# A change to a kernel

A Trainium2 kernel in Tile. Each change is traced through the code before it is run; then its result is given, and at the end why.

## The inputs

From the reference program:

~~~python
kernel_name = 'mk_adaln_ffn_d1_seqx_r2_fff9f0'
~~~

The reference program's inputs, by name, type and shape:

~~~text
x: float32 [4, 1024, 512]
cond_256: float32 [4, 128]
L0_cond_q_right: float32 [4, 128]
L0_cond_spectral_gate: float32 [1, 1, 1, 128]
L0_ffn_gate_w: float32 [8, 512]
L0_ffn_fc1_w: float32 [8, 2048, 512]
L0_ffn_fc1_b: float32 [8, 1, 2048]
L0_ffn_fc2_w: float32 [8, 2048, 512]
L0_ffn_fc2_b: float32 [8, 1, 512]
~~~

## The kernel

This version passes the check below.

~~~python
from contextlib import ExitStack
import concourse.bass as bass
import concourse.tile as tile
from concourse import mybir
from concourse.masks import make_identity, make_upper_triangular
from concourse._compat import with_exitstack
F32 = mybir.dt.float32
BF16 = mybir.dt.bfloat16
I32 = mybir.dt.int32
AF = mybir.ActivationFunctionType
ALU = mybir.AluOpType
AX = mybir.AxisListType
PSUM = bass.MemoryType.PSUM
P = 128
D = 512
NJ = 4
E = 8
K = 2
H = 2048
N = 4096
NT = N // P
CAP = K * (N // E)
NS = E * CAP // P
HALF = 512
PER = HALF // P
NG = 4
HG = H // NG
HB = HG // 2
NHC = H // P
DB = D // 2
EPS = 1e-8
SIGN_L = ((1, -1, -1, -1), (1, 1, -1, 1), (1, 1, 1, -1), (1, -1, 1, 1))
SIGN_R = ((1, 1, 1, 1), (-1, 1, -1, 1), (-1, 1, 1, -1), (-1, -1, 1, 1))
@with_exitstack
def kernel_body(
    ctx: ExitStack,
    tc: tile.TileContext,
    x: bass.AP,
    xt: bass.AP,
    quat: bass.AP,
    gw: bass.AP,
    b1: bass.AP,
    w1: bass.AP,
    w2: bass.AP,
    b2: bass.AP,
    out: bass.AP,
):
    nc = tc.nc
    V = nc.vector
    const = ctx.enter_context(tc.tile_pool(name="const", bufs=1))
    wpool = ctx.enter_context(tc.tile_pool(name="wpool", bufs=2))
    wsum = ctx.enter_context(tc.tile_pool(name="wsum", bufs=1))
    dram = ctx.enter_context(tc.tile_pool(name="dram", bufs=1, space=bass.MemoryType.DRAM))
    choice = dram.tile([N, 4], F32, name="choice")
    q_sb = const.tile([P, 9], F32, name="q_sb")
    gw_sb = const.tile([P, NJ, E], F32, name="gw_sb")
    b1_sb = const.tile([P, E, NHC], F32, name="b1_sb")
    nc.scalar.dma_start(q_sb, quat)
    nc.scalar.dma_start(gw_sb, gw)
    nc.scalar.dma_start(b1_sb, b1)
    ident = const.tile([P, P], F32, name="ident")
    make_identity(nc, ident)
    M = const.tile([P, NJ, NJ], F32, name="M")
    slot_tok = const.tile([P, NS], I32, name="slot_tok")
    slot_add = const.tile([P, NS], I32, name="slot_add")
    def load_w1(k):
        e, g = divmod(k, NG)
        w = wpool.tile([P, 2, 2, 2, HB], F32, tag="w1", name=f"w1_{k}")
        nc.sync.dma_start(w, w1[e, g])
        return w
    def load_w2(k):
        e, g = divmod(k, NG)
        w = wpool.tile([P, 2, 2, D], F32, tag="w2", name=f"w2_{k}")
        nc.sync.dma_start(
            w, w2[e, g * HG : (g + 1) * HG, :].rearrange("(a c p) d -> p a c d", p=P, c=2)
        )
        return w
    def sums(pool, tag, k, shape, b11, b12, b21, b22, minus=False):
        t = [pool.tile(shape, F32, tag=f"{tag}{i}", name=f"{tag}{i}_{k}") for i in range(4)]
        G = nc.gpsimd
        steps = [
            lambda: G.tensor_tensor(t[0], b12, b11, ALU.subtract),
            lambda: G.tensor_tensor(t[1], b22, t[0], ALU.subtract),
            lambda: G.tensor_tensor(t[2], *((b12, b22) if minus else (b22, b12)), ALU.subtract),
            lambda: G.tensor_tensor(t[3], b21, t[1], ALU.subtract),
        ]
        return [b11, b21, b22, t[3], t[0], t[1], t[2]], steps
    def left1(k, w):
        s = [wsum.tile([P, 2, HB], F32, tag=f"s{i}", name=f"s{i}_{k}") for i in range(4)]
        G = nc.gpsimd
        steps = [
            lambda: G.tensor_tensor(s[0], w[:, 1, 0], w[:, 1, 1], ALU.add),
            lambda: G.tensor_tensor(s[1], s[0], w[:, 0, 0], ALU.subtract),
            lambda: G.tensor_tensor(s[2], w[:, 0, 0], w[:, 1, 0], ALU.subtract),
            lambda: G.tensor_tensor(s[3], w[:, 0, 1], s[1], ALU.subtract),
        ]
        return [w[:, 0, 0], w[:, 0, 1], s[3], w[:, 1, 1], s[0], s[1], s[2]], steps
    def right2(k, w):
        return sums(
            wsum,
            "t",
            k,
            [P, 2, DB],
            w[:, 0, :, :DB],
            w[:, 0, :, DB:],
            w[:, 1, :, :DB],
            w[:, 1, :, DB:],
            minus=True,
        )
    with ExitStack() as rctx:
        rp = rctx.enter_context(tc.tile_pool(name="rp", bufs=1))
        xp = rctx.enter_context(tc.tile_pool(name="xp", bufs=3))
        oh = rctx.enter_context(tc.tile_pool(name="oh", bufs=2))
        rps = rctx.enter_context(tc.tile_pool(name="rps", bufs=1, space=PSUM))
        upper = rp.tile([P, P], BF16, name="upper")
        make_upper_triangular(nc, upper, 1.0, diag=False)
        ones = rp.tile([P, P], BF16, name="ones")
        nc.gpsimd.memset(ones, 1.0)
        def iota(shape, pattern, base, mult, name):
            i = rp.tile(shape, I32, name=name + "_i")
            nc.gpsimd.iota(i, pattern=pattern, base=base, channel_multiplier=mult)
            f = rp.tile(shape, F32, name=name)
            V.tensor_copy(f, i)
            return f
        lane = iota([P, P], [[1, P]], 0, 0, "lane")
        part = iota([P, 1], [[1, 1]], 0, 1, "part")
        rev = iota([P, E], [[-1, E]], E, 0, "rev")
        blk0 = iota([P, E], [[CAP // P, E]], 0, 0, "blk0")
        tno = iota([P, K, NT], [[0, K], [1, NT]], 0, 0, "tno")
        place = iota([P, CAP // P], [[P, CAP // P]], 0, 1, "place")
        qs = q_sb[:, 0:8].rearrange("p (s c) -> p s c", s=2)
        sq = rp.tile([P, 2, NJ], F32, name="sq")
        V.tensor_tensor(sq, qs, qs, ALU.mult)
        ss = rp.tile([P, 2], F32, name="ss")
        V.tensor_reduce(ss, sq, AX.X, ALU.add)
        V.tensor_scalar(ss, ss, EPS, None, ALU.add)
        rt = rp.tile([P, 2], F32, name="rt")
        nc.scalar.activation(rt, ss, AF.Sqrt)
        rr = rp.tile([P, 2], F32, name="rr")
        V.reciprocal(rr, rt)
        rt2 = rp.tile([P, 2], F32, name="rt2")
        V.tensor_tensor(rt2, ss, rr, ALU.mult)
        V.tensor_tensor(rt2, rt2, rt, ALU.add)
        V.tensor_scalar(rt2, rt2, 0.5, None, ALU.mult)
        V.reciprocal(rr, rt2)
        qn = rp.tile([P, 2, NJ], F32, name="qn")
        V.tensor_tensor(qn, qs, rr.unsqueeze(2).to_broadcast([P, 2, NJ]), ALU.mult)
        L = rp.tile([P, NJ, NJ], F32, name="L")
        R = rp.tile([P, NJ, NJ], F32, name="R")
        for i in range(NJ):
            for k in range(NJ):
                c = i ^ k
                V.tensor_scalar(
                    L[:, i, k : k + 1], qn[:, 0, c : c + 1], float(SIGN_L[i][k]), None, ALU.mult
                )
                V.tensor_scalar(
                    R[:, i, k : k + 1],
                    qn[:, 1, c : c + 1],
                    q_sb[:, 8:9],
                    float(SIGN_R[i][k]),
                    ALU.mult,
                    ALU.mult,
                )
        for k in range(NJ):
            left = L[:, :, k : k + 1].to_broadcast([P, NJ, NJ])
            right = R[:, k : k + 1, :].to_broadcast([P, NJ, NJ])
            if k == 0:
                V.tensor_tensor(M, left, right, ALU.mult)
            else:
                t = rp.tile([P, NJ, NJ], F32, tag="mt", name=f"mt{k}")
                V.tensor_tensor(t, left, right, ALU.mult)
                V.tensor_tensor(M, M, t, ALU.add)
        G = rp.tile([P, NJ, E], F32, name="G")
        for i in range(NJ):
            left = M[:, i, :].unsqueeze(2).to_broadcast([P, NJ, E])
            right = gw_sb[:, i : i + 1, :].to_broadcast([P, NJ, E])
            if i == 0:
                V.tensor_tensor(G, left, right, ALU.mult)
            else:
                t = rp.tile([P, NJ, E], F32, tag="gt", name=f"gt{i}")
                V.tensor_tensor(t, left, right, ALU.mult)
                V.tensor_tensor(G, G, t, ALU.add)
        lg_ps = rps.tile([P, NT, E], F32, name="lg_ps")
        per = 512 // P
        for b in range(N // 512):
            xb = xp.tile([P, NJ, 512], F32, tag="xb", name=f"xb{b}")
            nc.sync.dma_start(xb, xt[b])
            for tt in range(per):
                for j in range(NJ):
                    nc.tensor.matmul(
                        lg_ps[:, b * per + tt, :],
                        lhsT=xb[:, j, tt * P : (tt + 1) * P],
                        rhs=G[:, j, :],
                        start=(j == 0),
                        stop=(j == NJ - 1),
                    )
        w1_next, w2_next = load_w1(0), load_w2(0)
        left_next, steps = left1(0, w1_next)
        right_next, more = right2(0, w2_next)
        for f in [*steps, *more]:
            f()
        nc.sync.dma_start(out, x)
        TE = [P, NT, E]
        def over_e(a):
            return a.unsqueeze(2).to_broadcast(TE)
        mx = rp.tile([P, NT], F32, name="mx")
        V.tensor_reduce(mx, lg_ps, AX.X, ALU.max)
        sc = rp.tile(TE, F32, name="sc")
        V.tensor_tensor(sc, lg_ps, over_e(mx), ALU.subtract)
        nc.scalar.activation(sc, sc, AF.Exp)
        sm = rp.tile([P, NT], F32, name="sm")
        V.tensor_reduce(sm, sc, AX.X, ALU.add)
        V.reciprocal(sm, sm)
        V.tensor_tensor(sc, sc, over_e(sm), ALU.mult)
        mask = rp.tile([P, K, NT, E], BF16, name="mask")
        picked = rp.tile([P, NT, 4], F32, name="picked")
        top = rp.tile([P, K, NT], F32, name="top")
        revb = rev.unsqueeze(1).to_broadcast(TE)
        for j in range(K):
            V.tensor_reduce(top[:, j, :], sc, AX.X, ALU.max)
            eq = rp.tile(TE, F32, tag="eq", name=f"eq{j}")
            V.tensor_tensor(eq, sc, over_e(top[:, j, :]), ALU.is_equal)
            V.tensor_tensor(eq, eq, revb, ALU.mult)
            first = rp.tile([P, NT], F32, tag="first", name=f"first{j}")
            V.tensor_reduce(first, eq, AX.X, ALU.max)
            V.tensor_tensor(mask[:, j], revb, over_e(first), ALU.is_equal)
            nc.gpsimd.tensor_copy(picked[:, :, 2 + j], first)
            if j == 0:
                V.scalar_tensor_tensor(
                    sc.rearrange("p t e -> p (t e)"),
                    mask[:, j].rearrange("p t e -> p (t e)"),
                    -2.0,
                    sc.rearrange("p t e -> p (t e)"),
                    ALU.mult,
                    ALU.add,
                )
        den = rp.tile([P, NT], F32, name="den")
        V.tensor_tensor(den, top[:, 0, :], top[:, 1, :], ALU.add)
        V.reciprocal(den, den)
        for j in range(K):
            nc.gpsimd.tensor_tensor(picked[:, :, j], top[:, j, :], den, ALU.mult)
        nc.gpsimd.dma_start(choice.rearrange("(t p) c -> p t c", p=P), picked)
        KT = K * NT
        mask_f = mask.rearrange("p k t e -> p (k t e)")
        pre_ps = rps.tile([P, KT, E], F32, name="pre_ps")
        tot_ps = rps.tile([P, KT, E], F32, name="tot_ps")
        nc.tensor.matmul(
            tot_ps.rearrange("p n e -> p (n e)"), lhsT=ones, rhs=mask_f, start=True, stop=True
        )
        nc.tensor.matmul(
            pre_ps.rearrange("p n e -> p (n e)"), lhsT=upper, rhs=mask_f, start=True, stop=True
        )
        cum = rp.tile([P, KT, E], F32, tag="cum", bufs=2, name="cum0")
        V.memset(cum[:, 0:1, :], 0.0)
        V.tensor_copy(cum[:, 1:, :], tot_ps[:, : KT - 1, :])
        s = 1
        while s < KT:
            nxt = rp.tile([P, KT, E], F32, tag="cum", bufs=2, name=f"cum{s}")
            V.tensor_copy(nxt[:, :s, :], cum[:, :s, :])
            V.tensor_tensor(nxt[:, s:, :], cum[:, s:, :], cum[:, : KT - s, :], ALU.add)
            cum = nxt
            s *= 2
        count = rp.tile([P, E], F32, name="count")
        V.tensor_tensor(count, cum[:, KT - 1, :], tot_ps[:, KT - 1, :], ALU.add)
        rank = rp.tile([P, KT, E], F32, name="rank")
        V.tensor_tensor(rank, cum, pre_ps, ALU.add)
        mask_n = mask.rearrange("p k t e -> p (k t) e")
        V.tensor_tensor(rank, rank, mask_n, ALU.mult)
        loc = rp.tile([P, KT], F32, name="loc")
        V.tensor_reduce(loc, rank, AX.X, ALU.add)
        V.tensor_tensor(
            rank, mask_n, blk0.unsqueeze(1).to_broadcast([P, KT, E]), ALU.mult
        )
        hi = rp.tile([P, KT], F32, name="hi")
        V.tensor_reduce(hi, rank, AX.X, ALU.add)
        valid = rp.tile([P, KT], F32, name="valid")
        V.tensor_scalar(valid, loc, float(CAP), None, ALU.is_lt)
        loc_i = rp.tile([P, KT], I32, name="loc_i")
        V.tensor_copy(loc_i, loc)
        V.tensor_scalar(loc_i, loc_i, P - 1, None, ALU.bitwise_and)
        lo = rp.tile([P, KT], F32, name="lo")
        V.tensor_copy(lo, loc_i)
        up = rp.tile([P, KT], F32, name="up")
        V.tensor_tensor(up, loc, lo, ALU.subtract)
        V.scalar_tensor_tensor(hi, up, 1.0 / P, hi, ALU.mult, ALU.add)
        V.tensor_scalar(up, valid, -1000.0, 1000.0, ALU.mult, ALU.add)
        V.tensor_tensor(hi, hi, up, ALU.add)
        tok_ps = rps.tile([P, 2, NS], F32, name="tok_ps")
        CH = 16
        tno_f = tno.rearrange("p k t -> p (k t)")
        for c in range(KT // CH):
            cs = slice(c * CH, (c + 1) * CH)
            A = oh.tile([P, CH, P], BF16, tag="A", name=f"A{c}")
            V.tensor_tensor(
                A,
                lane.unsqueeze(1).to_broadcast([P, CH, P]),
                lo[:, cs].unsqueeze(2).to_broadcast([P, CH, P]),
                ALU.is_equal,
            )
            B = oh.tile([P, CH, NS], BF16, tag="B", name=f"B{c}")
            V.tensor_tensor(
                B,
                lane[:, :NS].unsqueeze(1).to_broadcast([P, CH, NS]),
                hi[:, cs].unsqueeze(2).to_broadcast([P, CH, NS]),
                ALU.is_equal,
            )
            W = oh.tile([P, CH, 2, NS], BF16, tag="W", name=f"W{c}")
            V.tensor_scalar(W[:, :, 0, :], B, part, None, ALU.mult)
            V.tensor_tensor(
                W[:, :, 1, :],
                B,
                tno_f[:, cs].unsqueeze(2).to_broadcast([P, CH, NS]),
                ALU.mult,
            )
            for i in range(CH):
                n = c * CH + i
                nc.tensor.matmul(
                    tok_ps.rearrange("p a s -> p (a s)"),
                    lhsT=A[:, i, :],
                    rhs=W[:, i].rearrange("p a s -> p (a s)"),
                    start=(n == 0),
                    stop=(n == KT - 1),
                )
        tok = rp.tile([P, 2, NS], F32, name="tok")
        V.tensor_copy(tok, tok_ps)
        tokf = rp.tile([P, NS], F32, name="tokf")
        V.scalar_tensor_tensor(tokf, tok[:, 1, :], float(P), tok[:, 0, :], ALU.mult, ALU.add)
        V.tensor_scalar(tokf, tokf, float(N - 1), None, ALU.min)
        V.tensor_copy(slot_tok, tokf)
        SE = [P, E, CAP // P]
        empty = rp.tile(SE, F32, name="empty")
        V.tensor_tensor(
            empty,
            place.unsqueeze(1).to_broadcast(SE),
            count.unsqueeze(2).to_broadcast(SE),
            ALU.is_ge,
        )
        use = rp.tile([P, NS], F32, name="use")
        V.scalar_tensor_tensor(
            use, empty.rearrange("p e s -> p (e s)"), float(N), tokf, ALU.mult, ALU.add
        )
        V.tensor_copy(slot_add, use)
    hp = ctx.enter_context(tc.tile_pool(name="hp", bufs=2))
    up = ctx.enter_context(tc.tile_pool(name="up", bufs=2))
    rp2 = ctx.enter_context(tc.tile_pool(name="rp2", bufs=1))
    vp = ctx.enter_context(tc.tile_pool(name="vp", bufs=3))
    xdp = ctx.enter_context(tc.tile_pool(name="xdp", bufs=2))
    xtp = ctx.enter_context(tc.tile_pool(name="xtp", bufs=1))
    xgp = ctx.enter_context(tc.tile_pool(name="xgp", bufs=4))
    op = ctx.enter_context(tc.tile_pool(name="op", bufs=2))
    ap = ctx.enter_context(tc.tile_pool(name="ap", bufs=1))
    sp = ctx.enter_context(tc.tile_pool(name="sp", bufs=2))
    ps_x = ctx.enter_context(tc.tile_pool(name="ps_x", bufs=1, space=PSUM))
    ps_1 = ctx.enter_context(tc.tile_pool(name="ps_1", bufs=2, space=PSUM))
    ps_2 = ctx.enter_context(tc.tile_pool(name="ps_2", bufs=3, space=PSUM))
    SLOTS = CAP // P
    NK = E * NG
    LAG = 2
    def gather(e, tiles, src, tag):
        out_tiles = []
        for st in tiles:
            t = xgp.tile([P, D], F32, tag=tag, name=f"{tag}_{e}_{st}")
            s = e * SLOTS + st
            nc.gpsimd.indirect_dma_start(
                out=t,
                out_offset=None,
                in_=src,
                in_offset=bass.IndirectOffsetOnAxis(ap=slot_tok[:, s : s + 1], axis=0),
            )
            out_tiles.append(t)
        return out_tiles
    def weights(e):
        c = sp.tile([P, SLOTS, 4], F32, tag="c", name=f"c_{e}")
        for st in range(SLOTS):
            s = e * SLOTS + st
            nc.gpsimd.indirect_dma_start(
                out=c[:, st, :],
                out_offset=None,
                in_=choice,
                in_offset=bass.IndirectOffsetOnAxis(ap=slot_tok[:, s : s + 1], axis=0),
            )
        mine = sp.tile([P, SLOTS, K], F32, tag="mine", name=f"mine_{e}")
        V.tensor_scalar(mine, c[:, :, K:], float(E - e), None, ALU.is_equal)
        V.tensor_tensor(mine, mine, c[:, :, :K], ALU.mult)
        w = sp.tile([P, SLOTS], F32, tag="w", name=f"w_{e}")
        V.tensor_reduce(w, mine, AX.X, ALU.add)
        return w
    class Slots:
        def __init__(self, e):
            self.e = e
            self.a = xdp.tile([P, NJ, HALF], F32, tag="xa", name=f"xa_{e}")
            self.c = xtp.tile([P, 2, HALF], F32, tag="xc", name=f"xc_{e}")
            self.b = xdp.tile([P, 2, HALF], F32, tag="xb", name=f"xb_{e}")
            self.xg = {}
        def gather(self, half):
            self.xg[half] = gather(
                self.e, range(half * PER, (half + 1) * PER), x, "xg"
            )
        def of(self, half, i):
            return self.a[:, i] if half == 0 else (self.c[:, i] if i < 2 else self.b[:, i - 2])
        def transposed(self, half, j, pool, tag):
            t = pool.tile([P, HALF], F32, tag=tag, name=f"xps_{self.e}_{half}_{j}")
            for st in range(PER):
                nc.tensor.transpose(
                    t[:, st * P : (st + 1) * P],
                    self.xg[half][st][:, j * P : (j + 1) * P],
                    ident,
                )
            return t
        def add(self, half, i, j, t):
            to = self.of(half, i)
            if j == 0:
                nc.scalar.activation(to, t, AF.Copy, scale=M[:, i, 0:1])
            else:
                V.scalar_tensor_tensor(to, t, M[:, i, j : j + 1], to, ALU.mult, ALU.add)
        def factors(self):
            return sums(
                xtp,
                "x",
                self.e,
                [P, 2, HALF],
                self.a[:, :2],
                self.c,
                self.a[:, 2:],
                self.b,
            )
    background = []
    def turn():
        if background:
            background.pop(0)()
    def product1(out, m, factors, n, first):
        for c in range(2):
            nc.tensor.matmul(
                out[:, m],
                lhsT=factors[0][n][:, c, m * P : (m + 1) * P],
                rhs=factors[1][n][:, c, :],
                start=first and c == 0,
                stop=c == 1,
                skip_group_check=True,
            )
    def product2(out, st0, factors, n, first):
        for m in range(2):
            for c in range(2):
                nc.tensor.matmul(
                    out[:, m],
                    lhsT=factors[0][n][:, c, (st0 + m) * P : (st0 + m + 1) * P],
                    rhs=factors[1][n][:, c, :],
                    start=first and m == 0 and c == 0,
                    stop=c == 1,
                    skip_group_check=True,
                )
    hidden = {}
    def layer1(k, factors):
        e, g = divmod(k, NG)
        lo, hi = (b1_sb[:, e, g * 4 + 2 * a : g * 4 + 2 * a + 2] for a in range(2))
        a = ps_1.tile([P, 2, HALF], F32, tag="p1", name=f"a1_{k}")
        b = ps_1.tile([P, 2, HALF], F32, tag="p1", name=f"b1_{k}")
        def new(pool, tag, name=None):
            return pool.tile([P, 2, HALF], F32, tag=tag, name=f"{name or tag}_{k}")
        def biased(to, m, bias, func=AF.Identity):
            nc.scalar.activation(to[:, m], a[:, m], func, bias=bias[:, m : m + 1])
        h11, h21, h22 = (new(hp, t) for t in ("h11", "h21", "h22"))
        s1, s2, s3, s4 = (new(hp, t) for t in ("hs1", "hs2", "hs3", "hs4"))
        hidden[k] = [h11, h21, s4, h22, s1, s2, s3]
        u1 = new(up, "u", "u1")
        for m in range(2):
            product1(a, m, factors, 0, True)
            biased(u1, m, lo)
            yield
        for m in range(2):
            product1(b, m, factors, 1, True)
            if m == 1:
                V.tensor_tensor(h11, b, u1, ALU.add)
                nc.scalar.activation(h11, h11, AF.Relu)
            yield
        u2 = new(up, "u", "u2")
        for m in range(2):
            product1(a, m, factors, 5, False)
            biased(u2, m, lo)
            yield
        for m in range(2):
            product1(b, m, factors, 4, True)
            yield
        u3 = new(up, "u", "u3")
        for m in range(2):
            product1(a, m, factors, 6, False)
            biased(u3, m, hi)
            if m == 1:
                V.tensor_tensor(h22, b, u3, ALU.add)
                nc.scalar.activation(h22, h22, AF.Relu)
            yield
        for m in range(2):
            product1(a, m, factors, 3, False)
            biased(h21, m, hi, AF.Relu)
            yield
        r12 = new(rp2, "r12")
        for m in range(2):
            product1(b, m, factors, 2, False)
            if m == 1:
                V.tensor_tensor(r12, b, u2, ALU.add)
                background[:0] = [
                    lambda: V.scalar_tensor_tensor(s1, r12, 0.0, h22, ALU.max, ALU.add),
                    lambda: V.tensor_tensor(s2, s1, h11, ALU.subtract),
                    lambda: V.scalar_tensor_tensor(s3, r12, 0.0, h11, ALU.max, ALU.subtract),
                    lambda: V.tensor_tensor(s4, h21, s2, ALU.subtract),
                ]
            yield
    def first_layers():
        xs = Slots(0)
        xs.gather(0)
        for j in range(NJ):
            t = xs.transposed(0, j, ps_2, "p2")
            for i in range(NJ):
                xs.add(0, i, j, t)
        xs.gather(1)
        xf, fill = xs.factors()
        left_f, w1_t, w2_t = left_next, None, None
        nxt = None
        for k in range(NK):
            e, g = divmod(k, NG)
            if k + 1 < NK:
                w1_t, w2_t = load_w1(k + 1), load_w2(k + 1)
                left_n, steps = left1(k + 1, w1_t)
                loaded[k + 1] = w2_t
            else:
                left_n, steps = None, []
            if g == 0 and e + 1 < E:
                nxt = Slots(e + 1)
            if g == NG - 1 and e + 1 < E:
                xf_n, fill_n = nxt.factors()
                steps = [f for pair in zip(steps, fill_n) for f in pair]
                per = 2
            else:
                per = 1
            for i, _ in enumerate(layer1(k, (left_f, xf))):
                if k == 0 and i in (0, 1, 2, 3):
                    t = xs.transposed(1, i, ps_2, "p2")
                    for c in range(NJ):
                        xs.add(1, c, i, t)
                    if i == 3:
                        for f in fill:
                            f()
                if e + 1 < E and g < 2 and k > 0 or k == 0 and i > 5:
                    half = g
                    if i == (6 if k == 0 else 0):
                        nxt.gather(half)
                    if i in (6, 8, 10, 12):
                        j = (i - 6) // 2
                        while background:
                            turn()
                        t = nxt.transposed(half, j, ps_x, "xps")
                        if j == 0:
                            for c in range(NJ):
                                nxt.add(half, c, j, t)
                        else:
                            background.extend(
                                lambda n=nxt, c=c, j=j, t=t, half=half: n.add(half, c, j, t)
                                for c in range(NJ)
                            )
                if i in (7, 8, 9, 13):
                    for f in steps[:per]:
                        f()
                    steps = steps[per:]
                yield
            left_f = left_n
            if g == NG - 1 and e + 1 < E:
                xf = xf_n
    loaded = {}
    rights = {0: right_next}
    def second_layers():
        state = {}
        def start(k, st0):
            e, g = divmod(k, NG)
            if g == 0 and st0 == 0:
                state["acc"] = ap.tile([P, SLOTS, D], F32, tag="acc", name=f"acc_{e}")
                b2_sb = op.tile([P, D], F32, tag="b2", bufs=1, name=f"b2_{e}")
                nc.gpsimd.dma_start(b2_sb, b2[e : e + 1, :].to_broadcast([P, D]))
                state["before"] = b2_sb.unsqueeze(1).to_broadcast([P, SLOTS, D])
            if g == 1 and st0 == 0:
                state["before"] = state["acc"]
            a = ps_2.tile([P, 2, DB], F32, tag="p2", name=f"a2_{k}_{st0}")
            v1 = vp.tile([P, 2, DB], F32, tag="v", name=f"v1_{k}_{st0}")
            product2(a, st0, (hidden[k], rights[k]), 0, True)
            V.tensor_tensor(v1, a, state["before"][:, st0 : st0 + 2, :DB], ALU.add)
            return a, v1
        units = [(k, st0) for k in range(NK) for st0 in range(0, PER, 2)]
        a, v1 = start(0, 0)
        yield
        for n, (k, st0) in enumerate(units):
            e, g = divmod(k, NG)
            acc, before = state["acc"], state["before"]
            factors = (hidden[k], rights[k])
            top, low = slice(st0, st0 + 2), slice(PER + st0, PER + st0 + 2)
            o11, o12 = acc[:, top, :DB], acc[:, top, DB:]
            o21, o22 = acc[:, low, :DB], acc[:, low, DB:]
            i12, i21, i22 = before[:, top, DB:], before[:, low, :DB], before[:, low, DB:]
            b = ps_2.tile([P, 2, DB], F32, tag="p2", name=f"b2_{k}_{st0}")
            product2(b, st0, factors, 1, True)
            V.tensor_tensor(o11, b, v1, ALU.add)
            yield
            v2 = vp.tile([P, 2, DB], F32, tag="v", name=f"v2_{k}_{st0}")
            product2(a, st0, factors, 5, False)
            V.tensor_tensor(v2, a, i12, ALU.add)
            yield
            product2(b, st0, factors, 4, True)
            yield
            v3 = vp.tile([P, 2, DB], F32, tag="v", name=f"v3_{k}_{st0}")
            product2(a, st0, factors, 6, False)
            V.tensor_tensor(v3, a, i22, ALU.add)
            V.tensor_tensor(o22, b, v3, ALU.add)
            yield
            last_of_group = st0 + 2 == PER
            if last_of_group and k + 1 < NK:
                rights[k + 1], more = right2(k + 1, loaded[k + 1])
                for f in more[:3]:
                    f()
            if n + 1 < len(units):
                ahead = start(*units[n + 1])
                yield
            product2(a, st0, factors, 3, False)
            V.tensor_tensor(o21, a, i21, ALU.add)
            yield
            product2(b, st0, factors, 2, False)
            V.tensor_tensor(o12, b, v2, ALU.add)
            if last_of_group and k + 1 < NK:
                more[3]()
            if g == NG - 1:
                if st0 == 0:
                    state["w"] = weights(e)
                tiles = (st0, st0 + 1, PER + st0, PER + st0 + 1)
                rows = gather(e, tiles, out, "xo")
                for st, xo in zip(tiles, rows):
                    s = e * SLOTS + st
                    o_sb = op.tile([P, D], F32, tag="o", name=f"o_{e}_{st}")
                    V.scalar_tensor_tensor(
                        o_sb, acc[:, st, :], state["w"][:, st : st + 1], xo, ALU.mult, ALU.add
                    )
                    nc.gpsimd.indirect_dma_start(
                        out=out,
                        out_offset=bass.IndirectOffsetOnAxis(ap=slot_add[:, s : s + 1], axis=0),
                        in_=o_sb,
                        in_offset=None,
                        bounds_check=N - 1,
                        oob_is_err=False,
                    )
            yield
            if n + 1 < len(units):
                a, v1 = ahead
    with tc.manual_schedule():
        first, second = first_layers(), second_layers()
        for _ in range(14 + LAG):
            next(first)
            turn()
        going = True
        while going:
            going = False
            for gen in (first, second):
                if next(gen, "end") != "end":
                    going = True
                turn()
def kernel(**inputs):
    import numpy as np
    import concourse.bacc as bacc
    from concourse.bass_utils import run_bass_kernel_spmd
    a = {k: np.asarray(v) for k, v in inputs.items()}
    x = np.ascontiguousarray(a["x"]).reshape(N, D)
    quat = np.concatenate(
        [
            a["cond_256"].T,
            a["L0_cond_q_right"].T,
            a["L0_cond_spectral_gate"].reshape(1, P).T,
        ],
        axis=1,
    )
    laid = {
        "x": x,
        "xt": x.reshape(N // 512, 512, NJ, P).transpose(0, 3, 2, 1),
        "quat": quat,
        "gw": a["L0_ffn_gate_w"].reshape(E, NJ, P).transpose(2, 1, 0),
        "b1": a["L0_ffn_fc1_b"].reshape(E, NHC, P).transpose(2, 0, 1),
        "w1": a["L0_ffn_fc1_w"].reshape(E, NG, 2, HB, 2, 2, P).transpose(0, 1, 6, 2, 4, 5, 3),
        "w2": a["L0_ffn_fc2_w"],
        "b2": a["L0_ffn_fc2_b"].reshape(E, D),
    }
    nc = bacc.Bacc("TRN2", target_bir_lowering=False, num_devices=1)
    arrays, args = {}, []
    for name, v in laid.items():
        v = np.ascontiguousarray(v)
        arrays[f"in_{name}_dram"] = v
        args.append(
            nc.dram_tensor(
                f"in_{name}_dram", v.shape, mybir.dt.from_np(v.dtype), kind="ExternalInput"
            ).ap()
        )
    args.append(nc.dram_tensor("out_0_dram", (N, D), F32, kind="ExternalOutput").ap())
    with tile.TileContext(nc) as tc:
        kernel_body(tc, *args)
    r = run_bass_kernel_spmd(nc, [arrays], core_ids=[0])
    return r.results[0]["out_0_dram"].reshape(4, 1024, D)
~~~

## The check

Each version is built for the chip and then run in the instruction-level simulator with its race detector on. The run must end, and the outputs must be finite and agree with the reference within bounds. A version can fail by a data race, a semaphore race, a deadlock, NaN or inf, wrong values, a read of memory that it has not written, or a refusal by the build. The simulator fills memory that was never written with NaN and refuses most reads of bytes that still belong to an earlier tile. Tile gives a tile its slot at its first write; tiles of one tag take their slots in the order in which the code first writes them, while other ready work may be reordered; a deadlock over slots is found when the kernel is built.

## Change 1, to the kernel above

~~~diff
--- before.py
+++ after.py
@@ -346,7 +346,7 @@
     vp = ctx.enter_context(tc.tile_pool(name="vp", bufs=3))
     xdp = ctx.enter_context(tc.tile_pool(name="xdp", bufs=2))
     xtp = ctx.enter_context(tc.tile_pool(name="xtp", bufs=1))
-    xgp = ctx.enter_context(tc.tile_pool(name="xgp", bufs=4))
+    xgp = ctx.enter_context(tc.tile_pool(name="xgp", bufs=8))
     op = ctx.enter_context(tc.tile_pool(name="op", bufs=2))
     ap = ctx.enter_context(tc.tile_pool(name="ap", bufs=1))
     sp = ctx.enter_context(tc.tile_pool(name="sp", bufs=2))
@@ -356,35 +356,51 @@
     SLOTS = CAP // P
     NK = E * NG
     LAG = 2
-    def gather(e, tiles, src, tag):
-        out_tiles = []
-        for st in tiles:
-            t = xgp.tile([P, D], F32, tag=tag, name=f"{tag}_{e}_{st}")
-            s = e * SLOTS + st
+    def gather(e, st, src):
+        t = xgp.tile([P, D], F32, tag="rows", name=f"rows_{e}_{st}")
+        s = e * SLOTS + st
+        nc.gpsimd.indirect_dma_start(
+            out=t,
+            out_offset=None,
+            in_=src,
+            in_offset=bass.IndirectOffsetOnAxis(ap=slot_tok[:, s : s + 1], axis=0),
+        )
+        return t
+    class Rows:
+        def __init__(self, e):
+            self.e = e
+            self.c = sp.tile([P, SLOTS, 4], F32, tag="c", name=f"c_{e}")
+            self.w = sp.tile([P, SLOTS], F32, tag="w", name=f"w_{e}")
+            self.rows = [None] * SLOTS
+        def gather_choice(self, st):
+            s = self.e * SLOTS + st
             nc.gpsimd.indirect_dma_start(
-                out=t,
-                out_offset=None,
-                in_=src,
-                in_offset=bass.IndirectOffsetOnAxis(ap=slot_tok[:, s : s + 1], axis=0),
-            )
-            out_tiles.append(t)
-        return out_tiles
-    def weights(e):
-        c = sp.tile([P, SLOTS, 4], F32, tag="c", name=f"c_{e}")
-        for st in range(SLOTS):
-            s = e * SLOTS + st
-            nc.gpsimd.indirect_dma_start(
-                out=c[:, st, :],
+                out=self.c[:, st, :],
                 out_offset=None,
                 in_=choice,
                 in_offset=bass.IndirectOffsetOnAxis(ap=slot_tok[:, s : s + 1], axis=0),
             )
-        mine = sp.tile([P, SLOTS, K], F32, tag="mine", name=f"mine_{e}")
-        V.tensor_scalar(mine, c[:, :, K:], float(E - e), None, ALU.is_equal)
-        V.tensor_tensor(mine, mine, c[:, :, :K], ALU.mult)
-        w = sp.tile([P, SLOTS], F32, tag="w", name=f"w_{e}")
-        V.tensor_reduce(w, mine, AX.X, ALU.add)
-        return w
+        def gather_rows(self, st):
+            self.rows[st] = gather(self.e, st, out)
+        def weights(self):
+            mine = sp.tile([P, SLOTS, K], F32, tag="mine", name=f"mine_{self.e}")
+            V.tensor_scalar(mine, self.c[:, :, K:], float(E - self.e), None, ALU.is_equal)
+            V.tensor_tensor(mine, mine, self.c[:, :, :K], ALU.mult)
+            V.tensor_reduce(self.w, mine, AX.X, ALU.add)
+        def store(self, st, acc):
+            s = self.e * SLOTS + st
+            o_sb = op.tile([P, D], F32, tag="o", name=f"o_{self.e}_{st}")
+            V.scalar_tensor_tensor(
+                o_sb, acc[:, st, :], self.w[:, st : st + 1], self.rows[st], ALU.mult, ALU.add
+            )
+            nc.gpsimd.indirect_dma_start(
+                out=out,
+                out_offset=bass.IndirectOffsetOnAxis(ap=slot_add[:, s : s + 1], axis=0),
+                in_=o_sb,
+                in_offset=None,
+                bounds_check=N - 1,
+                oob_is_err=False,
+            )
     class Slots:
         def __init__(self, e):
             self.e = e
@@ -393,9 +409,7 @@
             self.b = xdp.tile([P, 2, HALF], F32, tag="xb", name=f"xb_{e}")
             self.xg = {}
         def gather(self, half):
-            self.xg[half] = gather(
-                self.e, range(half * PER, (half + 1) * PER), x, "xg"
-            )
+            self.xg[half] = [gather(self.e, st, x) for st in range(half * PER, (half + 1) * PER)]
         def of(self, half, i):
             return self.a[:, i] if half == 0 else (self.c[:, i] if i < 2 else self.b[:, i - 2])
         def transposed(self, half, j, pool, tag):
@@ -425,9 +439,12 @@
                 self.b,
             )
     background = []
+    fetches = []
     def turn():
         if background:
             background.pop(0)()
+        if fetches:
+            fetches.pop(0)()
     def product1(out, m, factors, n, first):
         for c in range(2):
             nc.tensor.matmul(
@@ -540,9 +557,9 @@
                     if i == 3:
                         for f in fill:
                             f()
-                if e + 1 < E and g < 2 and k > 0 or k == 0 and i > 5:
-                    half = g
-                    if i == (6 if k == 0 else 0):
+                if e + 1 < E and g in (1, 2):
+                    half = g - 1
+                    if i == 0:
                         nxt.gather(half)
                     if i in (6, 8, 10, 12):
                         j = (i - 6) // 2
@@ -590,6 +607,12 @@
             e, g = divmod(k, NG)
             acc, before = state["acc"], state["before"]
             factors = (hidden[k], rights[k])
+            if g == NG - 2 and st0 == 0:
+                r = state["rows"] = Rows(e)
+                fetches.extend(lambda st=st, r=r: r.gather_choice(st) for st in range(SLOTS))
+                fetches.extend(lambda st=st, r=r: r.gather_rows(st) for st in range(SLOTS))
+            if g == NG - 1 and st0 == 0:
+                background.append(state["rows"].weights)
             top, low = slice(st0, st0 + 2), slice(PER + st0, PER + st0 + 2)
             o11, o12 = acc[:, top, :DB], acc[:, top, DB:]
             o21, o22 = acc[:, low, :DB], acc[:, low, DB:]
@@ -625,24 +648,8 @@
             if last_of_group and k + 1 < NK:
                 more[3]()
             if g == NG - 1:
-                if st0 == 0:
-                    state["w"] = weights(e)
-                tiles = (st0, st0 + 1, PER + st0, PER + st0 + 1)
-                rows = gather(e, tiles, out, "xo")
-                for st, xo in zip(tiles, rows):
-                    s = e * SLOTS + st
-                    o_sb = op.tile([P, D], F32, tag="o", name=f"o_{e}_{st}")
-                    V.scalar_tensor_tensor(
-                        o_sb, acc[:, st, :], state["w"][:, st : st + 1], xo, ALU.mult, ALU.add
-                    )
-                    nc.gpsimd.indirect_dma_start(
-                        out=out,
-                        out_offset=bass.IndirectOffsetOnAxis(ap=slot_add[:, s : s + 1], axis=0),
-                        in_=o_sb,
-                        in_offset=None,
-                        bounds_check=N - 1,
-                        oob_is_err=False,
-                    )
+                for st in (st0, st0 + 1, PER + st0, PER + st0 + 1):
+                    background.append(lambda st=st, r=state["rows"], acc=acc: r.store(st, acc))
             yield
             if n + 1 < len(units):
                 a, v1 = ahead
@@ -658,6 +665,8 @@
                 if next(gen, "end") != "end":
                     going = True
                 turn()
+        while background:
+            turn()
 def kernel(**inputs):
     import numpy as np
     import concourse.bacc as bacc
~~~

### Trace

1. The diff, hunk by hunk.
- `xgp` goes from `bufs=4` to `bufs=8`.
- `gather` now fetches one tile, under one tag `rows`. Before, there were two tags, `xg` and `xo`.
- The new class `Rows` holds `c` and `w` (pool `sp`), eight row tiles, `weights`, and `store`, which reads `acc[:, st, :]` and scatters to `out`.
- `Slots.gather` uses the new `gather`.
- `turn()` pops one `background` entry and one `fetches` entry.
- The x gathers for the next expert move from g = 0, 1 to g = 1, 2.
- `second_layers` queues choice and row fetches at g = 2 and `weights` at g = 3. It then queues four `store` closures at the end of each g = 3 unit, where the stores used to be issued inline.
- A final `while background: turn()` is added.

2. Space and operands. Before, two tags of 4 slots at 2 KiB gave 16 KiB; now one tag of 8 slots gives 16 KiB. `c`, `w` and `mine` keep their shapes. The moved fetches, weights and stores are the same indirect DMAs on the gpsimd queue and the same SBUF operations on Vector. No PSUM operand changes. Nothing here changes legality.

3. Step counts, needed for all orders. `layer1` yields 14 times per k (seven pairs). A unit of `second_layers` yields after o11, v2, product 4, v3/o22, the `start` ahead, o21 and o12: 7 times, so 14 per k, plus one yield at the beginning. The prologue runs 14 + 2 = 16 first steps. In loop trip m (from 1), first does zero-based step 15 + m, one `turn`, then second does its m-th step, one `turn`. There are therefore two pops per trip.

4. Are the choice rows and weights written before use? For e = 0, unit (2,0) begins in second step 30, where the 16 fetches are queued. At two per trip the choices are issued from the end of trip 30 to the first half of trip 34, and the rows by the first half of trip 38. `weights` is queued in step 44 or earlier: units start after 1 + 7n steps, and (3,0) is n = 6, so step 44. The count for (2,0), n = 4, agrees: step 30. All eight choices precede `weights`. The first stores are queued at the end of (3,0), step 50, behind `weights` in a first-in list. The prepended `r12` lambdas delay but do not swap them. This closes.

5. Can `rows` jam? The x gathers for expert 1 occur at first k = 1 and 2. Their last transposes are at k = 2, i = 12, zero-based step 40, trip 25, before the rows of trips 34 to 38. The x gather for expert 2 half 0 is at k = 5, i = 0, step 70, trip 55. By then stores 0, 1, 4, 5 (queued at step 50, with at most the four `r12` lambdas of k = 4, i = 13, trip 54, arriving later) have been issued in trips 50 to 52. Four slots are free on issue. The gather takes those four, so no cycle forms here.

6. Does the row gather see the previous expert's scatter? A token has two experts, so `out` rows of e must include what e − 1 added. Expert 0's stores are queued by the end of k = 3. Expert 1's row fetches come two k later, at k = 6. The scatters precede them in program order by many trips, and Tile tracks the accesses to `out`.

7. The remaining new delay is on `acc`. It is `ap.tile([P, SLOTS, D], F32, tag="acc", ...)` with `bufs=1`: one slot. For e = 0, unit (3,2) is n = 7. It starts at step 51 and ends with step 57, where stores for st 2, 3, 6, 7 are queued. Its `start(*units[n + 1])` at step 55 has already made `acc_1`, but only as a name; no write occurs there, since `v1` takes b2.

8. Where is `acc_1` first written? In the next unit's first step, second step 58: `V.tensor_tensor(o11, b, v1, ALU.add)`. Pops between step 57 and step 58: one `turn` after second in trip 57 and one after first in trip 58. Stores 2 and 3 are issued, while 6 and 7 stay queued. Could the list be drained otherwise? The `while background: turn()` loop runs only at g in (1, 2) and i in 6, 8, 10, 12. In trip 58 first is at step 73, which is k = 5, i = 3, so it is not reached. Could older entries lengthen the list? The `r12` lambdas of trip 54 are gone by trip 56, so the best case is two stores left over.

9. What follows in order? On Vector the o11 write of `acc_1` stands ahead of `store(6)` and `store(7)`, which read `acc_0` through the captured `acc=acc`. `acc_1` needs the single slot, which is released only after every reader of `acc_0`, including those two. Vector's queue is strict FIFO, as the Trainium skill's PSUM page states. The code is under `tc.manual_schedule()`, so the traced order is the one to keep. The write waits for stores that sit behind it on the same engine: a cycle. In the old code the four stores stood before the `yield`, so all readers preceded o11.

10. Could reordering avoid it? Only if the two stores were moved ahead of o11. They are ready, but a manual schedule exists to hold the written order; the printed lines do not show its internals, which leaves some doubt. Expert 7 has no successor, and its leftovers are drained by the final loop.

11. Weighing: fetch order, weights, row slots and the `out` dependence close. The `acc` slot is met at the first expert change, in every run of the traced order, and a slot cycle is found when the kernel is built. The forecast is a deadlock over the one `acc` slot.

Verdict before the run: it deadlocks (chance of passing: 13 in 100).

### Result

The version deadlocked.

~~~text
DeadlockException: Deadlock detected!
Tile acc_1_1637 (needed by I-1683, InstTensorTensor from kernel.py::622) is waiting for a slot of tag 'acc' of pool 'ap' (bufs=1); all of that tag's slots are held by acc_0_822.
Tile w2_6_1594 (needed by I-1595, InstDMACopy from kernel.py::74) is waiting for a slot of tag 'w2' of pool 'wpool' (bufs=2); all of that tag's slots are held by w2_4_1183, w2_5_1409.
If the tiles on a line above must be live at the same time, raise bufs= for their tag or give some of them another tag.
  line 705, in kernel: with tile.TileContext(nc) as tc:
~~~

## Trying a fix

Steps 8 and 9 found it: `acc_1_1637` is the tile first written by the `o11` add, I-1683, and `acc_0_822` still awaits the queued stores of tiles 6 and 7. The `w2_6_1594` line likely follows: `w2_4_1183` serves products behind that add.

~~~diff
--- before.py
+++ after.py
@@ -620,4 +620,7 @@
             b = ps_2.tile([P, 2, DB], F32, tag="p2", name=f"b2_{k}_{st0}")
             product2(b, st0, factors, 1, True)
+            if g == 0 and st0 == 0:
+                while background:
+                    turn()
             V.tensor_tensor(o11, b, v1, ALU.add)
             yield
~~~

At second step 58 the loop issues stores 6 and 7 before `acc_1` is written, so every reader of `acc_0` precedes it; the pattern repeats every 56 steps. A second `acc` slot would add 16 KiB to about 206 KiB and hardly fit. The `o` slots are freed by scatters already issued, and `fetches` is empty there. The remaining risk is an order fault after the first expert that the deadlock hid; a pass is likely. Chance of passing: 88 in 100.

The patched version passed the check.

The pass confirms that issuing the queued stores before `o11` clears the `acc` slot at each expert change, and that it hid no further fault that the check finds; the patched version was not run on a chip. The `w2` wait went with it, as the try called likely. The patch cures the fault. It gives up spreading the last two stores of each of experts 0 to 6 over later turns. The rough space total was not tested.

## Why change 1 failed

The rule comes from the message: a tile cannot be written while an earlier tile holds the only slot of its tag. Here that slot frees only after the last reader of `acc_0`. With readers behind the write in manual order, the wait cannot end. The earlier kernel issued all four stores inline before the `yield`, which put every reader ahead of the next expert's first write.

On a chip. The build stops while the instructions are being ordered, so no program exists and nothing reaches a chip.

The trace in hindsight. The forecast was right. Steps 7 to 9 decided it, and they hold: one `acc` slot, two pops between second steps 57 and 58, and `store(6)` and `store(7)` left behind the write.

Step 10 left open how far `tc.manual_schedule()` holds the written order; the printed lines do not show it. The deadlock settles that the two stores were not moved ahead of the write. The trace did not foresee the `w2_6` wait, which likely follows from the first: the patched version passes with the `w2` loads and slots unchanged.

To carry over. When a change defers the last uses of a tile into a queue under a manual schedule, count the pops before the first write of the later tile that needs its slot; with one slot, that is the next tile of the tag. Every use of the earlier tile on the same engine must be issued before that write.
